# A change to a kernel

A Trainium2 kernel in Tile for eight cores. Each change is traced through the code before it is run; then its result is given, and at the end why.

## The inputs

From the reference program:

~~~python
kernel_name = 'mk_flamingo_gated_d1_seqx_r2_f8ad22'
~~~

The reference program's inputs, by name, type and shape, before any split over the cores:

~~~text
x: bfloat16 [2, 2048, 512]
ctx_1024: bfloat16 [2, 77, 512]
g_xattn: bfloat16 [1]
g_ffn: bfloat16 [1]
L0_xattn_Wq: bfloat16 [512, 512]
L0_xattn_bq: bfloat16 [512]
L0_xattn_Wk: bfloat16 [512, 512]
L0_xattn_bk: bfloat16 [512]
L0_xattn_Wv: bfloat16 [512, 512]
L0_xattn_bv: bfloat16 [512]
L0_ffn_router_gate: bfloat16 [512, 8]
L0_ffn_gate_w: bfloat16 [8, 512, 2048]
L0_ffn_up_w: bfloat16 [8, 512, 2048]
L0_ffn_down_w: bfloat16 [8, 2048, 512]
~~~

## The kernel

This version passes the check below. Parts that the changes do not touch are left out, as marked.

~~~python
import math
import concourse.bass as bass
from concourse import mybir
from concourse.kernels.custom_comms.mesh import tile_mesh_alltoall_device
from concourse.replica_groups import get_cc_xor_peer_info
ACT = mybir.ActivationFunctionType
ALU = mybir.AluOpType
ET = mybir.EngineType
AX = mybir.AxisListType
BF = mybir.dt.bfloat16
F32 = mybir.dt.float32
I32 = mybir.dt.int32
U16 = mybir.dt.uint16
RG = [list(range(8))]
H = 512
NK = 4
NT = 4
NE = 8
CTX = 77
W = 64
CAP = 448
KEEP = 1280
XW = CAP + W
NI = 8
LG, CN, ON, MSG = 512, 528, 536, 544
E8 = ("core_a", "core_b", "hbm")
def input_shard_spec():
    return {
        "x": ("core_a", ("core_b", "hbm"), None),
        "ctx_1024": ("core_a", None, None),
    }
def kernel(tc, ins, outs):
    nc = tc.nc
    out = outs[0]
    vec, act, pool_e, pe = nc.vector, nc.scalar, nc.gpsimd, nc.tensor
    with (
        tc.sbuf_pool(name="const", bufs=1) as cp,
        tc.sbuf_pool(name="route", bufs=2) as rp,
        tc.psum_pool(name="ps", bufs=2) as psp,
    ):
        def psum(tag, dt=F32, cols=512):
            return psp.tile([128, cols], dt, name="ps_" + tag, tag=tag)
        xt = cp.tile([128, NT, H], BF, name="xt")
        gws = [cp.tile([128, NK, 1024], BF, name=f"gw{a}") for a in range(2)]
        uws = [cp.tile([128, NK, 1024], BF, name=f"uw{a}") for a in range(2)]
        dws = [cp.tile([128, NI, H], BF, name=f"dw{a}") for a in range(2)]
        x2 = cp.tile([128, NT, H], F32, name="x2")
        onehot = cp.tile([128, NT, NE * W], BF, name="onehot")
        lg = cp.tile([128, NT, NE], F32, name="lg")
        top = cp.tile([128, NT, NE], F32, name="top")
        mask = cp.tile([128, NT, NE], BF, name="mask")
        pT = cp.tile([128, NT, NK, 128], BF, name="pT")
        prT = cp.tile([128, NT, 128], BF, name="prT")
        co = cp.tile([128, NT], F32, name="co")
        vs = cp.tile([128, H], BF, name="vs")
        rt = cp.tile([128, 2, NK, NE], BF, name="rt")
        rs2 = cp.tile([128, NT], F32, name="rs2")
        ident = cp.tile([128, 128], BF, name="ident")
        ones = cp.tile([128, 128], BF, name="ones")
        before = cp.tile([128, 128], BF, name="before")
        slot = cp.tile([128, NE, W], BF, name="slot")
        lgall = cp.tile([128, NT, 8, NE], F32, name="lgall")
        cnq = cp.tile([128, NT * 8 * NE + 72], F32, name="cnq")
        nf = cp.tile([128, 1], F32, name="nf")
        flagi = cp.tile([128, 1], I32, name="flagi")
        mhalf = cp.tile([128, 1], F32, name="mhalf")
        ones_f = cp.tile([128, NE], F32, name="ones_f")
        sbufs = [cp.tile([128, CAP], BF, name=f"sil{j}") for j in range(3)]
        ubufs = [cp.tile([128, CAP], BF, name=f"upp{j}") for j in range(3)]
        ybufs = [cp.tile([128, NK, XW], BF, name=f"yT{j}") for j in range(2)]
        everys = [cp.tile([128, 8, H], BF, name=f"every{j}") for j in range(2)]
        xebufs = [cp.tile([128, NK, XW], BF, name=f"xe{j}") for j in range(4)]
        gv = ins["L0_ffn_gate_w"].rearrange("e (k p) i -> e p k i", p=128)
        uv = ins["L0_ffn_up_w"].rearrange("e (k p) i -> e p k i", p=128)
        dv = ins["L0_ffn_down_w"].rearrange("e (i p) h -> e p i h", p=128)
        pid = nc.sync.partition_id()
        pair2, half = pid & 6, pid & 1
        def load_expert(a):
            e = bass.ds(pair2 + a, 1)
            for q in range(2):
                s = slice(q * 512, (q + 1) * 512)
                c = bass.ds(half * 1024 + q * 512, 512)
                nc.sync.dma_start(out=gws[a][:, :, s], in_=gv[e, :, :, c])
                nc.sync.dma_start(out=uws[a][:, :, s], in_=uv[e, :, :, c])
            nc.sync.dma_start(out=dws[a][:], in_=dv[e, :, bass.ds(half * NI, NI), :])
        def rsqrt_var(st, rs):
            mv = rp.tile([128, 2], F32, name="mv")
            vec.bn_aggr(mv[:], st)
            ve = rp.tile([128, 1], F32, name="ve")
            vec.tensor_scalar(ve[:], mv[:, 1:2], 1e-5, None, op0=ALU.add)
            pool_e.tensor_tensor(rs, ve[:], mhalf[:], op=ALU.pow)
            return mv
        rcvs = {}
        cr = cp.tile([128, NE, 16], BF, name="cr")
        MA = 256 + 2 * NE
        def halves_of(tile):
            flat = tile[:].rearrange("p r m -> p (r m)")
            return [flat[:, 0:8 * MA].rearrange("p (r m) -> p r m", r=8), flat[:, 8 * MA:8 * MA + 2048].rearrange("p (r m) -> p r m", r=8)]
        def route(t):
            ps = psum("a")
            pe.matmul(ps[:], prT[:CTX, t, :], vs[:CTX, :], start=True, stop=True)
            x2b = rp.tile([128, H], BF, name="x2b")
            vec.scalar_tensor_tensor(x2[:, t, :], ps[:], co[:, t:t + 1], xt[:, t, :], op0=ALU.mult, op1=ALU.add)
            act.copy(x2b[:], x2[:, t, :])
            yield
            st = rp.tile([128, 6], F32, name="st")
            x2T = rp.tile([128, NK, 128], BF, name="x2T")
            vec.bn_stats(st[:], x2[:, t, :])
            yield
            ps = psum("a", BF)
            for k in range(NK):
                pe.transpose(ps[:, k * 128:(k + 1) * 128], x2b[:, k * 128:(k + 1) * 128], ident[:])
            act.copy(x2T[:].rearrange("p k c -> p (k c)"), ps[:])
            yield
            mv = rsqrt_var(st[:], rs2[:, t:t + 1])
            ps = psum("a")
            for m in range(2 * NK):
                pe.matmul(ps[:, 0:NE], x2T[:, m % NK, :], rt[:, m // NK, m % NK, :], start=(m == 0), stop=(m == 2 * NK - 1))
            vec.tensor_copy(lg[:, t, :], ps[:, 0:NE])
            vec.max(top[:, t, :], lg[:, t, :])
            vec.tensor_scalar(mask[:, t, :], lg[:, t, :], top[:, t, 1:2], None, op0=ALU.is_ge)
            yield
            ps = psum("a")
            pe.matmul(ps[:, 0:NE], before[:], mask[:, t, :], start=True, stop=True)
            pe.matmul(ps[:, NE:2 * NE], ones[:], mask[:, t, :], start=True, stop=True)
            pm = rp.tile([128, NE], BF, name="pm")
            vec.scalar_tensor_tensor(pm[:], mask[:, t, :], -128.0, ps[:, 0:NE], op0=ALU.mult, op1=ALU.add)
            snd = rp.tile([128, NE, MSG], BF, name="snd", bufs=1)
            sv = snd[:].rearrange("p (j h) m -> p j h m", h=2)
            act.copy(snd[:, :, CN:CN + NE], ps[:, None, NE:2 * NE].to_broadcast([128, NE, NE]))
            cnt2 = ps[:, NE:2 * NE].rearrange("p (a j) -> p j a", a=2)
            act.copy(sv[:, :, :, ON:ON + 2], cnt2[:, :, None, :].to_broadcast([128, NK, 2, 2]))
            yield
            oh = onehot[:, t, :].rearrange("p (e w) -> p e w", e=NE)
            vec.tensor_tensor(oh, slot[:], pm[:, :, None].to_broadcast([128, NE, W]), op=ALU.is_equal)
            yield
            xl2 = rp.tile([128, H], BF, name="xl2")
            vec.tensor_scalar(xl2[:], x2[:, t, :], mv[:, 0:1], rs2[:, t:t + 1], op0=ALU.subtract, op1=ALU.mult)
            lgm = snd[:, :, LG:LG + 2 * NE].bitcast(F32)
            vec.tensor_scalar(lgm, lg[:, t, None, :].to_broadcast([128, NE, NE]), rs2[:, t:t + 1], None, op0=ALU.mult)
            vec.memset(snd[:, :, ON + 2:MSG], 0.0)
            yield
            so = snd[:, :, 0:512].rearrange("p (j h) (a m) -> p j h a m", h=2, a=2)
            def double(k):
                s = slice(k * W, (k + 1) * W)
                vec.tensor_copy(so[:, :, 1, :, s], so[:, :, 0, :, s])
            for k in range(NK):
                ps = psum("a")
                pe.matmul(ps[:], xl2[:, k * 128:(k + 1) * 128], onehot[:, t, :], start=True, stop=True)
                for a in range(2):
                    o = sv[:, :, 0, a * 256 + k * W:a * 256 + (k + 1) * W]
                    act.copy(o, ps[:, a * 256:(a + 1) * 256].rearrange("p (j w) -> p j w", j=NK))
                if k:
                    double(k - 1)
                yield
            double(NK - 1)
            rcv = rp.tile([128, NE, MSG], BF, name="rcv")
            tile_mesh_alltoall_device(tc, rcv[:].bitcast(U16), snd[:].bitcast(U16), replica_groups=RG)
            rcvs[t] = rcv
        def route_first():
            ps = psum("a")
            pe.matmul(ps[:], prT[:CTX, 0, :], vs[:CTX, :], start=True, stop=True)
            x2b = rp.tile([128, H], BF, name="x2b")
            vec.scalar_tensor_tensor(x2b[:], ps[:], co[:, 0:1], xt[:, 0, :], op0=ALU.mult, op1=ALU.add)
            vec.scalar_tensor_tensor(x2[:, 0, :], ps[:], co[:, 0:1], xt[:, 0, :], op0=ALU.mult, op1=ALU.add)
            yield
            ps = psum("a", BF)
            for k in range(NK):
                pe.transpose(ps[:, k * 128:(k + 1) * 128], x2b[:, k * 128:(k + 1) * 128], ident[:])
            x2T = rp.tile([128, NK, 128], BF, name="x2T")
            act.copy(x2T[:].rearrange("p k c -> p (k c)"), ps[:])
            yield
            st = rp.tile([128, 6], F32, name="st")
            vec.bn_stats(st[:], x2[:, 0, :])
            mv = rsqrt_var(st[:], rs2[:, 0:1])
            yield
            ps = psum("a")
            for m in range(2 * NK):
                pe.matmul(ps[:, 0:NE], x2T[:, m % NK, :], rt[:, m // NK, m % NK, :], start=(m == 0), stop=(m == 2 * NK - 1))
            vec.tensor_copy(lg[:, 0, :], ps[:, 0:NE])
            vec.max(top[:, 0, :], lg[:, 0, :])
            vec.tensor_scalar(mask[:, 0, :], lg[:, 0, :], top[:, 0, 1:2], None, op0=ALU.is_ge)
            nb = rp.tile([128, 1], F32, name="nb")
            vec.scalar_tensor_tensor(nb[:], mv[:, 0:1], -1.0, rs2[:, 0:1], op0=ALU.mult, op1=ALU.mult)
            yield
            ps = psum("a")
            pe.matmul(ps[:, 0:NE], before[:], mask[:, 0, :], start=True, stop=True)
            pe.matmul(ps[:, NE:2 * NE], ones[:], mask[:, 0, :], start=True, stop=True)
            pm = rp.tile([128, NE], BF, name="pm")
            vec.scalar_tensor_tensor(pm[:], mask[:, 0, :], -128.0, ps[:, 0:NE], op0=ALU.mult, op1=ALU.add)
            cs = cp.tile([128, NE, 16], BF, name="cs")
            vec.memset(cs[:], 0.0)
            cnt2 = ps[:, NE:2 * NE].rearrange("p (a j) -> p j a", a=2)
            act.copy(cs[:, :, 0:NE], ps[:, None, NE:2 * NE].to_broadcast([128, NE, NE]))
            act.copy(cs[:].rearrange("p (j h) m -> p j h m", h=2)[:, :, :, NE:NE + 2], cnt2[:, :, None, :].to_broadcast([128, NK, 2, 2]))
            tile_mesh_alltoall_device(tc, cr[:].bitcast(U16), cs[:].bitcast(U16), replica_groups=RG, stream="counts")
            yield
            oh = onehot[:, 0, :].rearrange("p (e w) -> p e w", e=NE)
            xl2 = rp.tile([128, H], BF, name="xl2")
            act.activation(xl2[:], x2[:, 0, :], ACT.Identity, bias=nb[:], scale=rs2[:, 0:1])
            for a in range(2):
                e = slice(a * NK, (a + 1) * NK)
                vec.tensor_tensor(oh[:, e], slot[:, e], pm[:, e, None].to_broadcast([128, NK, W]), op=ALU.is_equal)
            snd, rcv = rp.tile([128, NE, MSG], BF, name="snd", bufs=1), rp.tile([128, NE, MSG], BF, name="rcv")
            sends, rcvs[0] = halves_of(snd), halves_of(rcv)
            lgm = sends[0][:, :, 256:MA].bitcast(F32)
            vec.tensor_scalar(lgm, lg[:, 0, None, :].to_broadcast([128, NE, NE]), rs2[:, 0:1], None, op0=ALU.mult)
            yield
            for a in range(2):
                sv = sends[a].rearrange("p (j h) m -> p j h m", h=2)
                for k in range(NK):
                    ps = psum("a" if k < 2 else "y")
                    pe.matmul(ps[:, 0:256], xl2[:, k * 128:(k + 1) * 128], onehot[:, 0, a * 256:(a + 1) * 256], start=True, stop=True)
                    (vec.tensor_copy if (k < 2 if a else k % 2) else act.copy)(sv[:, :, 0, k * W:(k + 1) * W], ps[:, 0:256].rearrange("p (j w) -> p j w", j=NK))
                if a:
                    yield
                vec.tensor_copy(sv[:, :, 1, 0:256], sv[:, :, 0, 0:256])
                tile_mesh_alltoall_device(tc, rcvs[0][a].bitcast(U16), sends[a].bitcast(U16), replica_groups=RG, stream=(None, "second")[a])
                yield
        def second_expert():
            r0 = rcvs[0][0]
            for b in (gws[1], uws[1]):
                vec.tensor_copy(b[0:1, 0, 0:1], r0[0:1, 0, 0:1])
                vec.tensor_copy(b[0:1, 0, 512:513], r0[0:1, 0, 0:1])
            vec.tensor_copy(dws[1][0:1, 0, 0:1], r0[0:1, 0, 0:1])
            load_expert(1)
        offis = {}
        def offsets(t):
            own = rcvs[t][:, :, ON:ON + 2] if t else cr[:, :, NE:NE + 2]
            cnt = rp.tile([128, 2, NE], F32, name="cnt")
            vec.tensor_copy(cnt[:], own.rearrange("p r a -> p a r"))
            cum = rp.tile([128, 2, NE + 1], F32, name="cum")
            vec.memset(cum[:, :, 0:1], 0.0)
            for a in range(2):
                vec.tensor_tensor_scan(cum[:, a, 1:NE + 1], ones_f[:], cnt[:, a, :], 0.0, op0=ALU.mult, op1=ALU.add)
            offi = rp.tile([128, 2, NE + 2], I32, name="offi")
            vec.tensor_scalar(offi[:, :, 0:NE], cum[:, :, 0:NE], float(CAP), None, op0=ALU.min)
            vec.tensor_scalar(offi[:, :, NE:NE + 1], cum[:, :, NE:NE + 1], float(CAP), 16.0, op0=ALU.min, op1=ALU.max)
            offis[t] = offi
        def load(t, a, lo, hi, eng, mn):
            return nc.values_load_multi_w_load_instructions(
                offis[t][0:1, a, lo:hi], engines=[eng], min_val=mn, max_val=CAP,
                skip_runtime_bounds_check_because="clamped by the instruction that writes it")[1]
        def compact_first(a):
            offs = load(0, a, 0, NE, ET.DVE, 0)
            for r in range(NE):
                window(xebufs[a], offs[r], rcvs[0][a][:, r, 0:256])
                if r % 2:
                    yield
        def window(xe, off, src):
            vec.tensor_copy(xe[:, :, bass.ds(off, W)], src.rearrange("p (k w) -> p k w", k=NK))
        def run(gen):
            for _ in gen:
                pass
        with (
            tc.sbuf_pool(name="prep", bufs=1) as pp, tc.sbuf_pool(name="front", bufs=2) as fp,
            tc.manual_schedule(engines={ET.PE, ET.Pool, ET.DVE, ET.Activation}),
        ):
            xv = ins["x"][0].rearrange("(t p) h -> p t h", p=128)
            ctx = pp.tile([128, H], BF, name="ctx")
            wk = pp.tile([128, NK, H], BF, name="wk")
            wq = pp.tile([128, NK, H], BF, name="wq")
            wv = pp.tile([128, NK, H], BF, name="wv")
            rows = pp.tile([1, 3 * H + 2], BF, name="rows")
            rtn = pp.tile([128, NK, NE], BF, name="rtn")
            nc.sync.dma_start(out=ctx[:CTX, :], in_=ins["ctx_1024"][0])
            nc.scalar.dma_start(out=rows[0:1, 0:H], in_=ins["L0_xattn_bq"][None, :])
            nc.sync.dma_start(out=wq[:], in_=ins["L0_xattn_Wq"].rearrange("(k p) h -> p k h", p=128))
            nc.scalar.dma_start(out=rows[0:1, H:2 * H], in_=ins["L0_xattn_bk"][None, :])
            nc.sync.dma_start(out=xt[:, 0, :], in_=xv[:, 0, :])
            nc.scalar.dma_start(out=rows[0:1, 2 * H:3 * H], in_=ins["L0_xattn_bv"][None, :])
            nc.sync.dma_start(out=wk[:], in_=ins["L0_xattn_Wk"].rearrange("(k p) h -> p k h", p=128))
            nc.sync.dma_start(out=xt[:, 1:NT, :], in_=xv[:, 1:NT, :])
            nc.sync.dma_start(out=wv[:], in_=ins["L0_xattn_Wv"].rearrange("(k p) h -> p k h", p=128))
            nc.sync.dma_start(out=rows[0:1, 3 * H:3 * H + 1], in_=ins["g_xattn"][None, :])
            nc.sync.dma_start(out=rows[0:1, 3 * H + 1:3 * H + 2], in_=ins["g_ffn"][None, :])
            nc.sync.dma_start(out=rtn[:], in_=ins["L0_ffn_router_gate"].rearrange("(k p) e -> p k e", p=128))
            load_expert(0)
            vec.memset(ident[:], 1.0)
            pool_e.affine_select(out=ident[:], in_=ident[:], pattern=[[-1, 128]], compare_op=ALU.is_equal, fill=0.0, base=0, channel_multiplier=1)
            vec.memset(ones[:], 1.0)
            pool_e.affine_select(out=before[:], in_=ones[:], pattern=[[1, 128]], compare_op=ALU.is_gt, fill=0.0, base=0, channel_multiplier=-1)
            vec.memset(mhalf[:], -0.5)
            vec.memset(ones_f[:], 1.0)
            for b in (*sbufs, *ubufs, *ybufs):
                vec.memset(b[:], 0.0)
            ps = psum("y")
            for _ in range(8):
                pe.matmul(ps[:, 0:CAP], ones[:], sbufs[0][:], start=True, stop=True)
            ps = psum("u")
            for m in range(2 * NK):
                pe.matmul(ps[:, m:m + 1], rows[0:1, m * 128:(m + 1) * 128], ones[0:1, 0:1], start=True, stop=True)
            bqB = pp.tile([128, NK, 128], BF, name="bqB")
            vec.tensor_copy(bqB[:], ps[:, 0:NK, None].to_broadcast([128, NK, 128]))
            bkT = pp.tile([128, NK], F32, name="bkT")
            vec.tensor_copy(bkT[:], ps[:, NK:2 * NK])
            ps = psum("g", BF)
            for k in range(NK):
                pe.transpose(ps[:, k * 128:k * 128 + CTX], ctx[:CTX, k * 128:(k + 1) * 128], ident[:CTX, :CTX])
            ctxT = pp.tile([128, NK, CTX], BF, name="ctxT")
            act.copy(ctxT[:], ps[:].rearrange("p (k c) -> p k c", k=NK)[:, :, :CTX])
            wqT = pp.tile([128, NK, H], BF, name="wqT")
            for ko in range(NK):
                ps = psum("y", BF)
                for ki in range(NK):
                    pe.transpose(ps[:, ki * 128:(ki + 1) * 128], wq[:, ki, ko * 128:(ko + 1) * 128], ident[:])
                act.copy(wqT[:, ko, :], ps[:])
            kT = pp.tile([128, NK, CTX], BF, name="kT")
            gT = pp.tile([128, NK, CTX], BF, name="gT")
            cx = cp.tile([128, 1], F32, name="cx")
            tg = cp.tile([128, 2], F32, name="tg")
            def attend(t0, n):
                ts = range(t0, t0 + n)
                mv = fp.tile([128, n, 2], F32, name=f"mv{t0}", bufs=1)
                for t in ts:
                    st = fp.tile([128, 6], F32, name=f"st{t}", bufs=1)
                    vec.bn_stats(st[:], xt[:, t, :])
                    vec.bn_aggr(mv[:, t - t0, :], st[:])
                rs = fp.tile([128, n], F32, name=f"rs{t0}", bufs=1)
                vec.tensor_scalar(rs[:], mv[:, :, 1], 1e-5, None, op0=ALU.add)
                pool_e.tensor_tensor(rs[:], rs[:], mhalf[:, 0:1].to_broadcast([128, n]), op=ALU.pow)
                if n > 1:
                    yield
                xT = fp.tile([128, n, NK, 128], BF, name=f"xT{t0}", bufs=1)
                xl = [fp.tile([128, H], BF, name=f"xln{t}", bufs=1) for t in ts]
                sps = psum("u")
                for t in ts:
                    i = t - t0
                    vec.tensor_scalar(xl[i][:], xt[:, t, :], mv[:, i, 0:1], rs[:, i:i + 1], op0=ALU.subtract, op1=ALU.mult)
                    yield
                if n > 1:
                    for i in range(n):
                        for k in range(NK):
                            pe.matmul(sps[:, i * CTX:(i + 1) * CTX], bqB[:, k, :], kT[:, k, :], start=(i == 0 and k == 0), stop=False)
                for t in ts:
                    i = t - t0
                    ps = psum("a", BF)
                    for k in range(NK):
                        pe.transpose(ps[:, k * 128:(k + 1) * 128], xl[i][:, k * 128:(k + 1) * 128], ident[:])
                    act.copy(xT[:, i].rearrange("p k c -> p (k c)"), ps[:])
                    yield
                ps = sps
                for i in range(n):
                    o = ps[:, i * CTX:(i + 1) * CTX]
                    if n == 1:
                        for k in range(NK):
                            pe.matmul(o, bqB[:, k, :], kT[:, k, :], start=(i == 0 and k == 0), stop=False)
                    for k in range(NK):
                        pe.matmul(o, xT[:, i, k, :], gT[:, k, :], start=False, stop=(i == n - 1 and k == NK - 1))
                if n > 1:
                    yield
                sc = ps[:, 0:n * CTX].rearrange("p (i c) -> p i c", i=n)
                nm = fp.tile([128, n], F32, name=f"nm{t0}", bufs=1)
                vec.reduce_max(nm[:], sc, axis=AX.X, negate=True)
                pr = fp.tile([128, n, CTX], BF, name=f"pr{t0}", bufs=1)
                sm = fp.tile([128, n], F32, name=f"sm{t0}", bufs=1)
                for i in range(n):
                    act.activation(pr[:, i, :], sc[:, i, :], ACT.Exp, bias=nm[:, i:i + 1], accum_out=sm[:, i:i + 1])
                yield
                ps = psum("g", BF)
                for i in range(n):
                    pe.transpose(ps[:CTX, i * 128:(i + 1) * 128], pr[:, i, :], ident[:])
                act.copy(prT[:CTX, t0:t0 + n, :], ps[:CTX, 0:n * 128].rearrange("p (i c) -> p i c", i=n))
                if n > 1:
                    yield
                vec.reciprocal(sm[:], sm[:])
                vec.tensor_scalar(co[:, t0:t0 + n], sm[:], cx[:, 0:1], None, op0=ALU.mult)
            at = [attend(0, 1), attend(1, 3)]
            ro = [route_first()]
            def a(t):
                next(at[t], None)
            def r(t):
                next(ro[t], None)
            a(0)
            pool_e.iota(slot[:], pattern=[[0, NE], [1, W]], base=-128, channel_multiplier=0, allow_small_or_imprecise_dtypes=True)
            ps = psum("g")
            for ko in range(NK):
                for ki in range(NK):
                    pe.matmul(ps[:, ko * CTX:(ko + 1) * CTX], wk[:, ki, ko * 128:(ko + 1) * 128], ctxT[:, ki, :], start=(ki == 0), stop=(ki == NK - 1))
            vec.tensor_tensor(kT[:], ps[:, 0:NK * CTX].rearrange("p (k c) -> p k c", k=NK), bkT[:, :, None].to_broadcast([128, NK, CTX]), op=ALU.add)
            a(0)
            ps = psum("g")
            for ki in range(NK):
                for ko in range(NK):
                    pe.matmul(ps[:, ki * CTX:(ki + 1) * CTX], wqT[:, ko, ki * 128:(ki + 1) * 128], kT[:, ko, :], start=(ko == 0), stop=(ko == NK - 1))
            act.copy(gT[:].rearrange("p k c -> p (k c)"), ps[:, :NK * CTX])
            a(1)
            a(0)
            ps = psum("g")
            pe.matmul(ps[:, 0:2], ones[0:1, :], rows[0:1, 3 * H:3 * H + 2], start=True, stop=True)
            for k in range(NK):
                pe.matmul(ps[:, NE:2 * NE], ones[:], rtn[:, k, :], start=(k == 0), stop=(k == NK - 1))
            act.activation(tg[:], ps[:, 0:2], ACT.Exp, scale=2.0)
            ps2 = psum("y")
            for k in range(NK):
                pe.matmul(ps2[:CTX, :], ctxT[:, k, :], wv[:, k, :], start=(k == 0), stop=False)
            pe.matmul(ps2[:CTX, :], ones[0:1, :CTX], rows[0:1, 2 * H:3 * H], start=False, stop=True)
            vec.tensor_scalar(tg[:], tg[:], 1.0, None, op0=ALU.add)
            vec.reciprocal(tg[:], tg[:])
            vec.tensor_scalar(tg[:], tg[:], -2.0, 1.0, op0=ALU.mult, op1=ALU.add)
            vec.tensor_scalar(cx[:], tg[:, 0:1], 1.0 / math.sqrt(float(H)), None, op0=ALU.mult)
            a(0)
            act.copy(vs[:CTX, :], ps2[:CTX, :])
            a(1)
            r(0)
            rm = pp.tile([128, NE], F32, name="rm")
            vec.tensor_scalar(rm[:], ps[:, NE:2 * NE], -1.0 / H, None, op0=ALU.mult)
            rc_ = pp.tile([128, NK, NE], F32, name="rc_")
            vec.tensor_tensor(rc_[:].rearrange("p k (a j) -> p k j a", a=2), rtn[:].rearrange("p k (j a) -> p k j a", a=2), rm[:, None, :].to_broadcast([128, NK, NE]).rearrange("p k (j a) -> p k j a", a=2), op=ALU.add)
            vec.tensor_copy(rt[:, 0], rc_[:])
            vec.tensor_tensor(rt[:, 1], rc_[:], rt[:, 0], op=ALU.subtract)
            r(0)
            r(0)
            a(1)
            r(0)
            r(0)
            a(1)
            r(0)
            a(1)
            r(0)
            a(1)
            a(1)
            r(0)
            a(1)
            offsets(0)
            a(1)
            r(0)
            a(1)
            c = compact_first(0)
            next(c)
            next(c)
            a(1)
            for g_ in (c, *at, *ro):
                run(g_)
            for b in everys:
                pool_e.memset(b[:], 0.0)
        with tc.sbuf_pool(name="ffn", bufs=2) as wp:
            gs = cp.tile([128, NT, NE], BF, name="gs")
            def exp_of_tanh(d, tmp):
                vec.tensor_scalar(tmp, d, -1.0, 1.0, op0=ALU.mult, op1=ALU.add)
                vec.reciprocal(tmp, tmp)
                vec.scalar_tensor_tensor(d, d, 1.0, tmp, op0=ALU.add, op1=ALU.mult)
            def gates(t0):
                ts, n = slice(t0, t0 + 2), 2
                ex = wp.tile([128, n, NE], F32, name="ex", bufs=1)
                vec.tensor_tensor(ex[:], lg[:, ts], top[:, ts, 0:1].to_broadcast([128, n, NE]), op=ALU.subtract)
                vec.tensor_tensor(ex[:], ex[:], rs2[:, ts, None].to_broadcast([128, n, NE]), op=ALU.mult)
                dn = wp.tile([128, n, NE], F32, name="dn", bufs=1)
                act.activation(ex[:], ex[:], ACT.Tanh, scale=0.5)
                yield
                exp_of_tanh(ex[:], dn[:])
                zs = wp.tile([128, n], F32, name="zs", bufs=1)
                vec.reduce_sum(zs[:], ex[:], axis=AX.X)
                gt = wp.tile([128, n, NE], F32, name="gt", bufs=1)
                vec.tensor_tensor(gt[:], ex[:], mask[:, ts], op=ALU.mult)
                s2 = wp.tile([128, n], F32, name="s2", bufs=1)
                vec.reduce_sum(s2[:], gt[:], axis=AX.X)
                den = wp.tile([128, n], F32, name="den", bufs=1)
                vec.scalar_tensor_tensor(den[:], zs[:], 1e-9, s2[:], op0=ALU.mult, op1=ALU.add)
                vec.reciprocal(den[:], den[:])
                vec.tensor_tensor(gt[:], gt[:], den[:, :, None].to_broadcast([128, n, NE]), op=ALU.mult)
                vec.tensor_scalar(gs[:, ts], gt[:], tg[:, 1:2], None, op0=ALU.mult)
            def combine_matrix(t):
                pg = wp.tile([128, NE, W], BF, name="pg")
                vec.tensor_tensor(pg[:], onehot[:, t, :].rearrange("p (e w) -> p e w", e=NE), gs[:, t, :, None].to_broadcast([128, NE, W]), op=ALU.mult)
                yield
                ps = psum("a", BF)
                pgf = pg[:].rearrange("p e w -> p (e w)")
                for j in range(NK):
                    pe.transpose(ps[:, j * 128:(j + 1) * 128], pgf[:, j * 128:(j + 1) * 128], ident[:])
                act.copy(pT[:, t].rearrange("p k c -> p (k c)"), ps[:])
            def limits():
                cn = cnq[:, 0:256].rearrange("p (t r e) -> p t r e", t=NT, r=8)
# ... lines 474 to 476 left out
                vec.reduce_sum(cnq[:, 320:328], ch.rearrange("p t e -> p e t"), axis=AX.X)
                yield
                vec.tensor_scalar(cnq[:, 256:288], cnq[:, 256:288], float(8 * W - CAP), None, op0=ALU.add)
                vec.tensor_scalar(cnq[:, 288:320], cnq[:, 288:320], float(NE * W - 256), None, op0=ALU.add)
                vec.tensor_scalar(cnq[:, 320:328], cnq[:, 320:328], float(32 * W - KEEP), None, op0=ALU.add)
                mx = wp.tile([128, 1], F32, name="mx", bufs=1)
                vec.reduce_max(mx[:], cnq[:, 0:328], axis=AX.X)
                vec.tensor_scalar(nf[:], mx[:], 0.0, None, op0=ALU.is_le)
                vec.tensor_scalar(flagi[:], mx[:], 0.0, None, op0=ALU.is_gt)
            def local_experts():
                pdv = nc.vector.partition_id()
                gd = nc.dram_tensor("gates_all", [NT, 8, NE, 128], F32)
                n = NT * 8
                with tc.sbuf_pool(name="local", bufs=1) as sp:
                    wide = [128, n, NE]
                    lx = sp.tile(wide, F32, name="lx")
                    vec.tensor_copy(lx[:].rearrange("p n (j a) -> p n j a", a=2), lgall[:].rearrange("p t r (a j) -> p (t r) j a", a=2))
                    first = sp.tile([128, NE], F32, name="first")
                    fi = sp.tile([128, NE], I32, name="fi")
                    pool_e.iota(fi[:], pattern=[[-1, NE]], base=NE, channel_multiplier=0)
                    vec.tensor_copy(first[:], fi[:])
                    rest = rp.tile([128, H], BF, name="x2b")[:].bitcast(F32).rearrange("p (n e) -> p n e", e=NE)
                    eq = rp.tile([128, NK, 128], BF, name="x2T")[:].rearrange("p k c -> p (k c)").bitcast(F32).rearrange("p (n e) -> p n e", e=NE)
                    sel = wp.tile([128, NE, W], BF, name="pg")[:].rearrange("p e w -> p (e w)").bitcast(F32).rearrange("p (n e) -> p n e", e=NE)
                    tops = [sp.tile([128, n], F32, name=f"top{j}") for j in range(2)]
                    mi = sp.tile([128, n], F32, name="mi")
                    src = lx[:]
                    for j in range(2):
                        vec.reduce_max(tops[j][:], src, axis=AX.X)
                        vec.tensor_tensor(eq, src, tops[j][:, :, None].to_broadcast(wide), op=ALU.is_equal)
                        vec.tensor_tensor(eq, eq, first[:, None, :].to_broadcast(wide), op=ALU.mult)
                        vec.reduce_max(mi[:], eq, axis=AX.X)
                        vec.tensor_tensor(eq, eq, mi[:, :, None].to_broadcast(wide), op=ALU.is_equal)
                        if j == 0:
                            vec.tensor_copy(sel, eq)
                            vec.scalar_tensor_tensor(rest, eq, -3e38, lx[:], op0=ALU.mult, op1=ALU.add)
                            src = rest
                        else:
                            vec.tensor_tensor(sel, sel, eq, op=ALU.add)
                    vec.tensor_tensor(lx[:], lx[:], tops[0][:, :, None].to_broadcast(wide), op=ALU.subtract)
                    act.activation(lx[:], lx[:], ACT.Tanh, scale=0.5)
                    exp_of_tanh(lx[:], rest)
                    z, den = (sp.tile([128, n], F32, name=q) for q in ("z", "den"))
# ... lines 520 to 522 left out
                    vec.scalar_tensor_tensor(den[:], z[:], 1e-9, den[:], op0=ALU.mult, op1=ALU.add)
                    vec.reciprocal(den[:], den[:])
                    vec.tensor_tensor(lx[:], lx[:], den[:, :, None].to_broadcast(wide), op=ALU.mult)
                    idf = sp.tile([128, 128], F32, name="idf")
                    vec.tensor_copy(idf[:], ident[:])
                    lxf = lx[:].rearrange("p n e -> p (n e)")
                    gdf = gd[:, :, :, :].rearrange("t r e p -> (t r e) p")
                    for b in range(2):
                        ps = psum("a")
                        pe.transpose(ps[:, 0:128], lxf[:, b * 128:(b + 1) * 128], idf[:])
                        gt_ = sp.tile([128, 128], F32, name=f"gT{b}")
                        vec.tensor_copy(gt_[:], ps[:, 0:128])
                        nc.sync.dma_start(out=gdf[b * 128:(b + 1) * 128, :], in_=gt_[:])
                    own = sp.tile([128, NT, NE], F32, name="own")
                    vec.tensor_copy(own[:, :, None, :], lx[:].rearrange("p (t r) e -> p t r e", t=NT)[:, :, bass.ds(pdv, 1), :])
                    bi = sp.tile([128, NT, 8], I32, name="bi")
                    pool_e.iota(bi[:], pattern=[[128, NT], [512, 8]], base=0, channel_multiplier=1)
                    pos = sp.tile([128, NT], F32, name="pos")
                    vec.tensor_copy(pos[:, :, None], bi[:, :, bass.ds(pdv, 1)])
                    rel = sp.tile([128, NT, NT], F32, name="rel")
                    for c in range(NT):
                        vec.tensor_scalar(rel[:, c, :], pos[:], -128.0 * c, None, op0=ALU.add)
                    spare = rp.tile([128, NE, MSG], BF, name="snd", bufs=1)[:].rearrange("p e m -> p (e m)")[:, 0:2048]
                    def view(flat, dt):
                        return flat.bitcast(dt).rearrange("p (r c) -> p r c", r=8)
                    ii = view(spare, I32)
                    pool_e.iota(ii, pattern=[[512, 8], [1, 128]], base=0, channel_multiplier=0)
                    idx = view(xebufs[3][:].rearrange("p k c -> p (k c)"), F32)
                    vec.tensor_copy(idx, ii)
                    xT = xebufs[2][:].rearrange("p k (t c) -> p k t c", t=NT)
                    for t in range(NT):
                        st = rp.tile([128, 6], F32, name="st")
                        vec.bn_stats(st[:], x2[:, t, :])
                        mv = rp.tile([128, 2], F32, name="mv")
                        vec.bn_aggr(mv[:], st[:])
                        xl2 = rp.tile([128, H], BF, name="xl2")
                        vec.tensor_scalar(xl2[:], x2[:, t, :], mv[:, 0:1], rs2[:, t:t + 1], op0=ALU.subtract, op1=ALU.mult)
                        ps = psum("a", BF)
                        for k in range(NK):
                            pe.transpose(ps[:, k * 128:(k + 1) * 128], xl2[:, k * 128:(k + 1) * 128], ident[:])
                        vec.tensor_copy(xT[:, :, t, :], ps[:].rearrange("p (k c) -> p k c", k=NK))
                    rank, wg, part = (sp.tile([128, NT], F32, name=q) for q in ("rank", "wg", "part"))
                    gB = view(xt[:].rearrange("p t h -> p (t h)"), F32)
                    more = view(xebufs[0][:].rearrange("p k c -> p (k c)"), F32)
                    same = view(spare, F32)
                    gw_, uw_ = (rp.tile([128, NK, 128], BF, name="x2T") for _ in range(2))
                    dw_ = rp.tile([128, H], BF, name="x2b")
                    sl, hh = (wp.tile([128, H], BF, name="fin") for _ in range(2))
                    with tc.For_i(0, NE) as e:
                        vec.memset(rank[:], 0.0)
                        for c in range(NT):
                            nc.sync.dma_start(out=gB[:, :, None, :], in_=gd[c, :, bass.ds(e, 1), :][None].to_broadcast([128, 8, 1, 128]))
                            for t in range(NT):
                                g1 = own[:, t, bass.ds(e, 1)]
# ... lines 577 to 581 left out
                            vec.tensor_tensor(rank[:], rank[:], part[:], op=ALU.add)
                        vec.tensor_scalar(rank[:], rank[:], float(KEEP), tg[:, 1:2], op0=ALU.is_lt, op1=ALU.mult)
                        vec.tensor_tensor(wg[:, :, None], rank[:, :, None], own[:, :, bass.ds(e, 1)], op=ALU.mult)
                        with tc.For_i(0, 2 * NI) as i:
                            nc.sync.dma_start(out=gw_[:], in_=gv[bass.ds(e, 1), :, :, bass.ds(i * 128, 128)])
                            nc.sync.dma_start(out=uw_[:], in_=uv[bass.ds(e, 1), :, :, bass.ds(i * 128, 128)])
                            nc.sync.dma_start(out=dw_[:], in_=dv[bass.ds(e, 1), :, bass.ds(i, 1), :])
                            g, u = psum("g"), psum("u")
                            for k in range(NK):
# ... lines 591 to 595 left out
                            for t in range(NT):
                                y = psum("a")
                                pe.matmul(y[:], hh[:, t * 128:(t + 1) * 128], dw_[:], start=True, stop=True)
                                vec.scalar_tensor_tensor(x2[:, t, :], y[:], wg[:, t:t + 1], x2[:, t, :], op0=ALU.mult, op1=ALU.add)
            def arrived(t):
                logits = rcvs[t][:, :, LG:LG + 2 * NE] if t else rcvs[0][0][:, :, 256:MA]
                counts = rcvs[t][:, :, CN:CN + NE] if t else cr[:, :, 0:NE]
                vec.tensor_copy(lgall[:, t], logits.bitcast(F32))
                vec.tensor_scalar(cnq[:, t * 64:(t + 1) * 64].rearrange("p (r e) -> p r e", r=8), counts, -float(W), None, op0=ALU.add)
            def compact(t):
                offs = [load(t, a, 0, NE, ET.DVE, 0) for a in range(2)]
                for r in range(NE):
                    for a in range(2):
                        window(xebufs[2 * (t % 2) + a], offs[a][r], rcvs[t][:, r, a * 256:(a + 1) * 256])
                    if r % 2:
                        yield
            backs = {}
            def expert(t, a, side):
                def at(step):
                    for f in side.get(step, ()):
                        f()
# ... lines 617 to 623 left out
                def pd(ap):
                    return ap.shape_from_register(preg)
                def ad(ap):
                    return ap.shape_from_register(areg)
                hT = wp.tile([128, NI, CAP], BF, name="hT")
# ... lines 629 to 645 left out
            def give_back(t, a):
                yT = ybufs[a]
                ret = wp.tile([128, NE, 4 * W], BF, name="ret")
                offs = load(t, a, 0, NE, ET.DVE, 0)
                for r in range(NE):
                    vec.tensor_copy(ret[:, r, :].rearrange("p (k w) -> p k w", k=NK), yT[:, :, bass.ds(offs[r], W)])
                    if r == 3:
                        yield
                back = wp.tile([128, NE, 4 * W], BF, name="back")
                tile_mesh_alltoall_device(tc, back[:], ret[:], replica_groups=RG)
                backs[t, a] = back
            LAST = NT - 1
            pieces = {}
            ACT_R = ((), (2, 5, 7))
            last_offs = {}
            def last_offsets(p):
                last_offs[p] = [load(LAST, 1, 0, NE, e, 0) for e in (ET.DVE, ET.Activation)[:1 + p]]
            def half_of(name, n):
                tile = wp.tile([128, n, 4 * W], BF, name=name)
                return tile[:].rearrange("p r w -> p (r w)")[:, 0:n * 2 * W].rearrange("p (r w) -> p r w", r=n)
            def give_back_piece(p):
                ret = half_of("ret", NE)
                for r in range(NE):
                    (act.copy if r in ACT_R[p] else vec.tensor_copy)(ret[:, r, :].rearrange("p (k w) -> p k w", k=2), ybufs[1][:, 2 * p:2 * p + 2, bass.ds(last_offs[p][1 if r in ACT_R[p] else 0][r], W)])
                back = half_of("back", NE)
                tile_mesh_alltoall_device(tc, back, ret, replica_groups=RG)
                pieces[p] = back
            def combine_piece(p):
                bk = pieces[p].rearrange("p (j h) (k w) -> p h k j w", h=2, k=2)
                bv = wp.tile([128, NK, NK, W], BF, name="bv")[:, 0:2]
                vec.tensor_tensor(bv, bk[:, 0], bk[:, 1], op=ALU.add)
                bvf = bv.rearrange("p k j w -> p k (j w)")
                for jp in range(2):
                    ps = psum("a", BF)
                    for k in range(2):
                        pe.transpose(ps[:, k * 128:(k + 1) * 128], bvf[:, k, jp * 128:(jp + 1) * 128], ident[:])
                    (vec.tensor_copy if jp else act.copy)(yws[LAST][:, 2 + jp, p * 256:(p + 1) * 256], ps[:, 0:256])
            def finish_last():
                every = everys[LAST % 2]
                accs = [psum(q) for q in ("g", "u")]
                fins = [wp.tile([128, H], BF, name="fin")[:, 0:256] for _ in range(2)]
                def sums(p, js):
                    for j in js:
                        pe.matmul(accs[p][:, 0:256], pT[:, LAST, j, :], yws[LAST][:, j, p * 256:(p + 1) * 256], start=(j == 0), stop=(j == NK - 1))
# ... lines 690 to 708 left out
            def route_to_0(arm):
                rank = arm.logical % 8
                to = get_cc_xor_peer_info(arm.logical, rank, node_id_4=arm.node_id_4)
                first = arm.logical - rank
                inc = sum(bin(get_cc_xor_peer_info(first + r, r, node_id_4=arm.node_id_4).peer_dma_mask).count("1") for r in range(1, 8))
                return rank, to, inc
            outv = out[:, :, :].rearrange("b s h -> (b s) h").rearrange("(r t p) h -> t p r h", r=8, t=NT)
            yws = {}
            def combine_half(t, a):
                bk = backs[t, a][:].rearrange("p (j h) (k w) -> p h k j w", h=2, k=NK)
                bv = wp.tile([128, NK, NK, W], BF, name="bv")
# ... lines 720 to 722 left out
                if a == 0:
                    yws[t] = wp.tile([128, NK, H], BF, name="yw", bufs=3)
# ... lines 725 to 731 left out
            def finish(t):
# ... lines 733 to 735 left out
                fin = wp.tile([128, H], BF, name="fin")
# ... lines 737 to 748 left out
            def stepper(gen):
                return lambda: next(gen, None)
# ... lines 751 to 757 left out
                    def add(step, *fs):
                        side.setdefault(step, []).extend(fs)
                    def halves(step, tt, aa):
                        c = combine_half(tt, aa)
                        add(step, stepper(c))
                        add(step + 2, stepper(c))
# ... lines 764 to 823 left out
~~~

## The check

Each version is built for the chip and then run in the instruction-level simulator with its race detector on. The run must end, and the outputs must be finite and agree with the reference within bounds. A version can fail by a data race, a semaphore race, a deadlock, NaN or inf, wrong values, a read of memory that it has not written, or a refusal by the build. The simulator fills memory that was never written with NaN and refuses most reads of bytes that still belong to an earlier tile. Tile gives a tile its slot at its first write; tiles of one tag take their slots in the order in which the code first writes them, while other ready work may be reordered; a deadlock over slots is found when the kernel is built. The race detector takes semaphore waits and drains, with what follows from them, as order. Queue order serves between TensorE's matmuls and transposes, except in the row-tile case below; on another engine it does not order a compute instruction's write after an earlier compute instruction's read, whatever the distance. It also counts as data races, when nothing orders them, two engines on one PSUM bank and 32-partition quadrant, reads included; two matmuls from different row tiles of one tiling mode into one bank and quadrant; and two Pool instructions in which different Q7 cores both read or both write the same 16 partitions, the cores being counted from each operand's start partition. A wait on an engine's compute instruction covers its earlier compute instructions. Most reads of SBUF or PSUM bytes last written under another tensor's name are refused, padding included.

## Change 1, to the kernel above

~~~diff
--- before.py
+++ after.py
@@ -161,18 +161,20 @@
             ps = psum("a")
             pe.matmul(ps[:], prT[:CTX, 0, :], vs[:CTX, :], start=True, stop=True)
             x2b = rp.tile([128, H], BF, name="x2b")
-            vec.scalar_tensor_tensor(x2b[:], ps[:], co[:, 0:1], xt[:, 0, :], op0=ALU.mult, op1=ALU.add)
-            vec.scalar_tensor_tensor(x2[:, 0, :], ps[:], co[:, 0:1], xt[:, 0, :], op0=ALU.mult, op1=ALU.add)
+            for c in (slice(0, 256), slice(256, 512)):
+                vec.scalar_tensor_tensor(x2b[:, c], ps[:, c], co[:, 0:1], xt[:, 0, c], op0=ALU.mult, op1=ALU.add)
+            x2s = ps
             yield
             ps = psum("a", BF)
+            x2T = rp.tile([128, NK, 128], BF, name="x2T")
             for k in range(NK):
                 pe.transpose(ps[:, k * 128:(k + 1) * 128], x2b[:, k * 128:(k + 1) * 128], ident[:])
-            x2T = rp.tile([128, NK, 128], BF, name="x2T")
-            act.copy(x2T[:].rearrange("p k c -> p (k c)"), ps[:])
-            yield
+                if k % 2:
+                    act.copy(x2T[:, k - 1:k + 1].rearrange("p k c -> p (k c)"), ps[:, (k - 1) * 128:(k + 1) * 128])
+            yield
+            vec.scalar_tensor_tensor(x2[:, 0, :], x2s[:], co[:, 0:1], xt[:, 0, :], op0=ALU.mult, op1=ALU.add)
             st = rp.tile([128, 6], F32, name="st")
             vec.bn_stats(st[:], x2[:, 0, :])
-            mv = rsqrt_var(st[:], rs2[:, 0:1])
             yield
             ps = psum("a")
             for m in range(2 * NK):
@@ -180,6 +182,7 @@
             vec.tensor_copy(lg[:, 0, :], ps[:, 0:NE])
             vec.max(top[:, 0, :], lg[:, 0, :])
             vec.tensor_scalar(mask[:, 0, :], lg[:, 0, :], top[:, 0, 1:2], None, op0=ALU.is_ge)
+            mv = rsqrt_var(st[:], rs2[:, 0:1])
             nb = rp.tile([128, 1], F32, name="nb")
             vec.scalar_tensor_tensor(nb[:], mv[:, 0:1], -1.0, rs2[:, 0:1], op0=ALU.mult, op1=ALU.mult)
             yield
@@ -270,11 +273,11 @@
             nc.sync.dma_start(out=xt[:, 0, :], in_=xv[:, 0, :])
             nc.scalar.dma_start(out=rows[0:1, 2 * H:3 * H], in_=ins["L0_xattn_bv"][None, :])
             nc.sync.dma_start(out=wk[:], in_=ins["L0_xattn_Wk"].rearrange("(k p) h -> p k h", p=128))
+            nc.scalar.dma_start(out=rows[0:1, 3 * H:3 * H + 1], in_=ins["g_xattn"][None, :])
+            nc.sync.dma_start(out=wv[:], in_=ins["L0_xattn_Wv"].rearrange("(k p) h -> p k h", p=128))
+            nc.scalar.dma_start(out=rows[0:1, 3 * H + 1:3 * H + 2], in_=ins["g_ffn"][None, :])
             nc.sync.dma_start(out=xt[:, 1:NT, :], in_=xv[:, 1:NT, :])
-            nc.sync.dma_start(out=wv[:], in_=ins["L0_xattn_Wv"].rearrange("(k p) h -> p k h", p=128))
-            nc.sync.dma_start(out=rows[0:1, 3 * H:3 * H + 1], in_=ins["g_xattn"][None, :])
-            nc.sync.dma_start(out=rows[0:1, 3 * H + 1:3 * H + 2], in_=ins["g_ffn"][None, :])
-            nc.sync.dma_start(out=rtn[:], in_=ins["L0_ffn_router_gate"].rearrange("(k p) e -> p k e", p=128))
+            nc.scalar.dma_start(out=rtn[:], in_=ins["L0_ffn_router_gate"].rearrange("(k p) e -> p k e", p=128))
             load_expert(0)
             vec.memset(ident[:], 1.0)
             pool_e.affine_select(out=ident[:], in_=ident[:], pattern=[[-1, 128]], compare_op=ALU.is_equal, fill=0.0, base=0, channel_multiplier=1)
@@ -316,6 +319,8 @@
                     st = fp.tile([128, 6], F32, name=f"st{t}", bufs=1)
                     vec.bn_stats(st[:], xt[:, t, :])
                     vec.bn_aggr(mv[:, t - t0, :], st[:])
+                    if n > 1:
+                        yield
                 rs = fp.tile([128, n], F32, name=f"rs{t0}", bufs=1)
                 vec.tensor_scalar(rs[:], mv[:, :, 1], 1e-5, None, op0=ALU.add)
                 pool_e.tensor_tensor(rs[:], rs[:], mhalf[:, 0:1].to_broadcast([128, n]), op=ALU.pow)
@@ -384,42 +389,42 @@
                 for ko in range(NK):
                     pe.matmul(ps[:, ki * CTX:(ki + 1) * CTX], wqT[:, ko, ki * 128:(ki + 1) * 128], kT[:, ko, :], start=(ko == 0), stop=(ko == NK - 1))
             act.copy(gT[:].rearrange("p k c -> p (k c)"), ps[:, :NK * CTX])
-            a(1)
+            ps2 = psum("y")
+            pe.matmul(ps2[:CTX, :], ones[0:1, :CTX], rows[0:1, 2 * H:3 * H], start=True, stop=False)
+            for k in range(2):
+                pe.matmul(ps2[:CTX, :], ctxT[:, k, :], wv[:, k, :], start=False, stop=False)
             a(0)
             ps = psum("g")
             pe.matmul(ps[:, 0:2], ones[0:1, :], rows[0:1, 3 * H:3 * H + 2], start=True, stop=True)
             for k in range(NK):
                 pe.matmul(ps[:, NE:2 * NE], ones[:], rtn[:, k, :], start=(k == 0), stop=(k == NK - 1))
             act.activation(tg[:], ps[:, 0:2], ACT.Exp, scale=2.0)
-            ps2 = psum("y")
-            for k in range(NK):
-                pe.matmul(ps2[:CTX, :], ctxT[:, k, :], wv[:, k, :], start=(k == 0), stop=False)
-            pe.matmul(ps2[:CTX, :], ones[0:1, :CTX], rows[0:1, 2 * H:3 * H], start=False, stop=True)
-            vec.tensor_scalar(tg[:], tg[:], 1.0, None, op0=ALU.add)
-            vec.reciprocal(tg[:], tg[:])
-            vec.tensor_scalar(tg[:], tg[:], -2.0, 1.0, op0=ALU.mult, op1=ALU.add)
-            vec.tensor_scalar(cx[:], tg[:, 0:1], 1.0 / math.sqrt(float(H)), None, op0=ALU.mult)
+            rm = pp.tile([128, NE], F32, name="rm")
+            act.activation(rm[:], ps[:, NE:2 * NE], ACT.Copy, scale=-1.0 / H)
+            for k in range(2, NK):
+                pe.matmul(ps2[:CTX, :], ctxT[:, k, :], wv[:, k, :], start=False, stop=(k == NK - 1))
+            pool_e.tensor_scalar(tg[:], tg[:], 1.0, -1.0, op0=ALU.add, op1=ALU.pow)
+            pool_e.tensor_scalar(tg[:], tg[:], -2.0, 1.0, op0=ALU.mult, op1=ALU.add)
+            pool_e.tensor_scalar(cx[:], tg[:, 0:1], 1.0 / math.sqrt(float(H)), None, op0=ALU.mult)
+            rc_ = pp.tile([128, NK, NE], F32, name="rc_")
+            pool_e.tensor_tensor(rc_[:].rearrange("p k (a j) -> p k j a", a=2), rtn[:].rearrange("p k (j a) -> p k j a", a=2), rm[:, None, :].to_broadcast([128, NK, NE]).rearrange("p k (j a) -> p k j a", a=2), op=ALU.add)
+            pool_e.tensor_copy(rt[:, 0], rc_[:])
+            pool_e.tensor_tensor(rt[:, 1], rc_[:], rt[:, 0], op=ALU.subtract)
+            a(1)
+            a(1)
             a(0)
             act.copy(vs[:CTX, :], ps2[:CTX, :])
-            a(1)
             r(0)
-            rm = pp.tile([128, NE], F32, name="rm")
-            vec.tensor_scalar(rm[:], ps[:, NE:2 * NE], -1.0 / H, None, op0=ALU.mult)
-            rc_ = pp.tile([128, NK, NE], F32, name="rc_")
-            vec.tensor_tensor(rc_[:].rearrange("p k (a j) -> p k j a", a=2), rtn[:].rearrange("p k (j a) -> p k j a", a=2), rm[:, None, :].to_broadcast([128, NK, NE]).rearrange("p k (j a) -> p k j a", a=2), op=ALU.add)
-            vec.tensor_copy(rt[:, 0], rc_[:])
-            vec.tensor_tensor(rt[:, 1], rc_[:], rt[:, 0], op=ALU.subtract)
+            r(0)
+            r(0)
+            r(0)
             r(0)
             r(0)
             a(1)
-            r(0)
-            r(0)
             a(1)
             r(0)
-            a(1)
-            r(0)
-            a(1)
-            a(1)
+            for _ in range(6):
+                a(1)
             r(0)
             a(1)
             offsets(0)
~~~

### Trace

1. The hunks, in order.
- (h1) `route_first` first step: `x2b` is written in two 256-column halves, and the write of `x2[:, 0, :]` leaves this step. `x2s = ps` keeps the first tag "a" PSUM tile alive. The second step copies the transposes out in two halves. A third step writes `x2` from `x2s` and takes `bn_stats`.
- (h2) `rsqrt_var` moves behind the router mask.
- (h3) The two gate scalars and `rtn` go on the ACT queue, and `wv` goes ahead of `xt[:, 1:NT]`.
- (h4) `attend` gains a yield per tile when `n > 1`.
- (h5) The main order changes. `ps2` (tag "y") starts earlier with the bias row first, `rm` goes to ACT, the `tg`, `cx`, `rc_` and `rt` work goes to Pool, and the `a(1)`/`r(0)` calls are reordered.

2. h1, lifetime of `x2s`. Does a later "a" tile take its slot before the late read? Tag "a" has two slots. Call the tile of r1 A1.
- r2 takes A2 in the other slot with `ps = psum("a", BF)`.
- r3 reads A1 in `vec.scalar_tensor_tensor(x2[:, 0, :], x2s[:], ...)`.
- r4 takes A3, which needs a slot that A1 or A2 has freed.

The new call list has six `r(0)` in a row after `act.copy(vs...)`, so no transpose of `attend(1, 3)`, which also uses "a", lies between. PE's first write of A3 waits for a DVE read that is earlier in every order. That read depends only on A1, `co` and `xt`. No cycle.

3. h1, the transposes. After k=1, `act.copy(x2T[:, k - 1:k + 1]...)` reads columns 0:256 while transposes k=2 and 3 write 256:512 of the same bank. Is this ACT against PE on one bank? The Trainium skill's PSUM page says that two engines on one bank and quadrant collide even at disjoint columns. Both accesses belong to the one tile `ps`, though, and Tile orders any same-bank pair of two engines within a tensor. Transpose k=2 therefore waits for the copy. The copy depends on transposes 0 and 1 only, so the wait resolves. A transpose overwrites, so cleared bits do no harm. The pairs are 128 wide, even and aligned. At k=3 the slice is 256:512 and `x2T[:, 2:4]`, so all four blocks are filled before the r4 matmuls.

4. h1, first writers. `x2b[:, c]` covers 0:256 and 256:512, the full width, before transposes that read 128-column blocks. `x2[:, 0, :]` is now written at r3. The loop name `c` is local to the generator and leaves the outer `c = compact_first(0)` alone.

5. h2. `st` is written in r3 and read by `bn_aggr` in r4, and no other `rp` "st" tile comes between. `rs2[:, 0:1]` is written by Pool in r4. Router logits and mask use `lg` without `rs2`, so the mask does not depend on the moved call.

6. h3. The two scalar DMAs write adjacent 2-byte columns 1536 and 1537 of `rows`. They are disjoint destinations, and the matmul on `rows[0:1, 3 * H:3 * H + 2]` needs both completions, which Tile tracks per access. `rtn` is a plain load, legal on the ACT hardware queue. All these issues stand ahead of any compute on ACT and wait on no data. `wv` before `xt[:, 1:NT]` changes time only.

7. h4, the generator count. `attend(1, 3)` now goes:
- #1-3 statistics, #4 `rs`, #5-7 `xl`, #8-10 transposes, #11 scores, #12 exp, #13 `prT`, #14 `co`.

The calls are two before `a(0)`'s last step (#1, #2), then after r6 #3 and #4, then r7, then #5-10, r8, #11, `offsets(0)`, #12, r9, #13, two steps of `c`, #14. Nothing is left over, and the final `run` would finish any remainder. `mv[:, t - t0, :]` is complete after #3, before `mv[:, :, 1]` is read at #4. #8 needs `kT` and #11 needs `gT`, both written long before.

8. h5, steps of `route_first`: r1 `x2b`, r2 `x2T`, r3 `x2`, r4 mask, r5 counts exchange, r6 `oh`/`snd`/`rcv`, r7 first exchange, r8 second fill, r9 second exchange. Does anything read its result too soon? `offsets(0)` reads `cr`, sent in r5. `compact_first(0)` reads `rcvs[0][0]`, sent in r7, and starts after r9. r1 needs `prT[:, 0]` and `co[:, 0:1]`, written in `a(0)`'s fourth step, and `vs`; all stand before. r4 needs `rt`, written by Pool earlier in the text.

9. h5, the `ps2` group. Tag "y" goes warm-up in slot 0, `wqT` in slots 1, 0, 1, 0, then `ps2` in slot 1, whose last reader was the ACT copy of `wqT` for ko=2. The bias matmul has `start=True` over `[:77, 0:512]`, clears three quadrants and sets every column. Four `ctxT` matmuls follow with `start=False`, `stop` at k=3. Between k=1 and k=2 come `attend(0)` step three (tag "u") and the gate and router sums (tag "g"), in other banks, so no other `start` clears `ps2`. The K=1 matmul and the K=128 ones both start at row 0, so no two row tiles of one mode meet and queue order serves. The next "y" tile is in r7, after `act.copy(vs[:CTX, :], ps2[:CTX, :])`.

10. h5, tag "g". `ctxT` transposes in slot 0, `kT` product 1, `gT` product 0, gate/router 1, `a(0)` `prT` 0, `a(1)` `prT` 1. The gate tile is read by ACT alone (`tg`, `rm`). The `start=True` at columns 8:16 clears bits of columns 0:2 but not their data, and that group is closed.

11. h5, Pool operands. `tg`, `cx`, `rm`, `rc_`, `rtn` and `rt` are all SBUF; the PSUM reads stay on ACT. Do the Pool instructions break the core rule? Every operand starts at partition 0 and spans 128, so core k reads and writes its own 16 partitions each time, and the dependencies `tg` to `cx` and `rc_` to `rt` stay on one core besides being tracked by Tile. `(tg + 1) ** -1` then `-2x + 1` gives the same tanh; the base is above 1, so no NaN. `pow` is already used on Pool by `rsqrt_var`. `ACT.Copy` with an immediate `scale=-1.0 / H` gives the scaled `rm`. The `rt` views keep three free dims.

12. h5, a cycle across the queues? Pool's new block waits for ACT (`tg`, `rm`), which waits for PE, which waits for DMAs. `a(0)`'s fourth step waits on DVE for `cx` from Pool. Pool's preceding work is the `attend(0)` power and the `slot` iota. No instruction waits on one later in another queue that in turn waits for it.

13. The left-out lines (parts of `combine_half`, `expert`, `finish`, `finish_last`, `gates`, `limits`, `local_experts`) follow this phase; `tg`, `x2`, `rs2` and `lg` reach them with the same contents.

14. No fault follows from the steps. The riskiest new access is the late read of `x2s`, closed by the six adjacent `r(0)` calls that put it before `ps = psum("a")` of r4. Next is the half-bank ACT copy, closed by same-tile bank ordering. The residual risk is a builder limit on the Pool `tensor_scalar` with `pow` or on the scaled `Copy`. The forecast is a pass.

Verdict before the run: it passes the check (chance of passing: 86 in 100).

### Result

The version was refused by the build.

~~~text
AssertionError: tensor_scalar on nc.gpsimd: op0=add and op1=pow must each be one of bypass, add, subtract, mult, max, min, is_equal, is_gt, is_ge, is_le, is_lt, the Pool engine's TENSOR_SCALAR op set (neuron-cc: NCC_IXCG966 "Instruction engine check failed (Pool)"; a bit-vector op pair is a Vector-engine-only form there, NCC_IBIR766). not_equal and the bit-vector ops run on nc.vector.tensor_scalar; divide, pow, mod and abs_max on neither engine's tensor_scalar
~~~

## Trying a fix

The build refuses a `tensor_scalar` on `nc.gpsimd` with op0=add and op1=pow: both must be in the Pool engine's listed set, which has `add` but not `pow`. The one line with that pair is the added `pool_e.tensor_scalar(tg[:], tg[:], 1.0, -1.0, op0=ALU.add, op1=ALU.pow)`, which stands for the former add and `vec.reciprocal`. Step 14 only feared such a limit. Step 11 argued from `rsqrt_var`, but its Pool `pow` is a `tensor_tensor`, another instruction. The other added Pool `tensor_scalar` lines use `mult` and `add`, which are listed. A repair must form 1 / (tg + 1) from legal instructions. A separate add and a Pool `tensor_tensor` with `pow` and a tile of -1.0 keep the work off DVE, as the change intends; `vec.reciprocal` would put part of it back.

~~~diff
--- before.py
+++ after.py
@@ -285,4 +285,6 @@
             pool_e.affine_select(out=before[:], in_=ones[:], pattern=[[1, 128]], compare_op=ALU.is_gt, fill=0.0, base=0, channel_multiplier=-1)
             vec.memset(mhalf[:], -0.5)
+            mone = pp.tile([128, 1], F32, name="mone")
+            vec.memset(mone[:], -1.0)
             vec.memset(ones_f[:], 1.0)
             for b in (*sbufs, *ubufs, *ybufs):
@@ -404,5 +406,6 @@
             for k in range(2, NK):
                 pe.matmul(ps2[:CTX, :], ctxT[:, k, :], wv[:, k, :], start=False, stop=(k == NK - 1))
-            pool_e.tensor_scalar(tg[:], tg[:], 1.0, -1.0, op0=ALU.add, op1=ALU.pow)
+            pool_e.tensor_scalar(tg[:], tg[:], 1.0, None, op0=ALU.add)
+            pool_e.tensor_tensor(tg[:], tg[:], mone[:, 0:1].to_broadcast([128, 2]), op=ALU.pow)
             pool_e.tensor_scalar(tg[:], tg[:], -2.0, 1.0, op0=ALU.mult, op1=ALU.add)
             pool_e.tensor_scalar(cx[:], tg[:, 0:1], 1.0 / math.sqrt(float(H)), None, op0=ALU.mult)
~~~

The add is in the listed set, and the in-place `tensor_tensor` power with a broadcast exponent has the form that `attend` already builds on Pool. The base is above 1, so the result is finite. `mone` is written on DVE long before its use and adds one small tile to `prep`, whose tiles are gone before `ffn` opens. A refusal of the scaled `ACT.Copy` or of a mixed-dtype Pool operation could still have been hidden; both look ordinary, so a pass is likely. Chance of passing: 84 in 100.

The patched version passed the check.

The pass confirms that the split form builds and that the hidden refusals the forecast allowed for do not occur; the patched version was not run on a chip. The patch cures the fault for the check and keeps the `tg` arithmetic on Pool as the change intended. It gives up only the fused form, at the price of one more Pool instruction, a small tile and a `vec.memset`. No other printed line pairs `pow` with `tensor_scalar`.

## Why change 1 failed

The rule that decides the case is an op list kept per instruction and engine, and the build refuses the line whatever its ordering, slots or values. By the message, `pow` is in neither Pool's nor the Vector engine's `tensor_scalar`, so issuing the fused line on DVE instead would not help. Before the change these lines were safe because DVE did the add with `vec.tensor_scalar` and the inversion with `vec.reciprocal`, so no `tensor_scalar` carried a power.

On a chip. The build refuses this version, so no program exists and nothing reaches a chip.

The trace in hindsight. Step 11 went wrong. It checked memory, partitions and values of the new Pool lines, but carried the legality of `pow` from one instruction to another.

The printed code held a clue. `rsqrt_var` does its add with `vec.tensor_scalar` and then its power with a separate `pool_e.tensor_tensor` against the constant tile `mhalf`, and `attend` does the same. A constant tile for a fixed exponent suggests that the fused form may not be available, though it does not prove it. Step 14 named the right risk but ranked it behind the late read of `x2s` and the half-bank copy. The other risk it left open, the scaled `Copy`, did not materialise: the patched version keeps that line and passes.

Step 12 says that Pool's preceding work is the `attend(0)` power and the `slot` iota; the two `affine_select` calls come earlier still, with no effect on the result. Step 13 counts `gates` among the functions with left-out lines, though it is printed whole, and omits the stretches left out after `stepper`; this too had no effect. Step 11 also says that the `rt` views keep three free dims: the rearranged views of `rc_`, `rtn` and `rm` have three, but `rt[:, 0]` and `rt[:, 1]` have two, again with no effect.

To carry over. When a change moves arithmetic to another engine or another instruction, or fuses two operations into one, check each ALU op against that very instruction on that engine; `pow` in a Pool `tensor_tensor` does not make it legal in `tensor_scalar`.
